# A change to a kernel

A Trainium2 kernel in Tile for eight cores. Each change is traced through the code before it is run; then its result is given, and at the end why.

## The inputs

From the reference program:

~~~python
kernel_name = 'mk_hybrid_d1_jaxref_r4_0f58e4'
~~~

The reference program's inputs, by name, type and shape, before any split over the cores:

~~~text
L0_attn_a_x: bfloat16 [32, 512, 256]
L0_attn_a_ln1_g: bfloat16 [256]
L0_attn_a_ln1_b: bfloat16 [256]
L0_attn_a_w_qkv: bfloat16 [256, 768]
L0_attn_a_b_qkv: bfloat16 [768]
L0_attn_a_w_out: bfloat16 [256, 256]
L0_attn_a_b_out: bfloat16 [256]
L0_attn_a_ln2_g: bfloat16 [256]
L0_attn_a_ln2_b: bfloat16 [256]
L0_attn_a_w1: bfloat16 [256, 1024]
L0_attn_a_b1: bfloat16 [1024]
L0_attn_a_w2: bfloat16 [1024, 256]
L0_attn_a_b2: bfloat16 [256]
L0_attn_b_Wq: bfloat16 [256, 256]
L0_attn_b_bq: bfloat16 [256]
L0_attn_b_Wk: bfloat16 [256, 256]
L0_attn_b_bk: bfloat16 [256]
L0_attn_b_Wv: bfloat16 [256, 256]
L0_attn_b_bv: bfloat16 [256]
L0_attn_b_Wo: bfloat16 [256, 256]
L0_attn_b_bo: bfloat16 [256]
L0_ffn_expert_embeddings: bfloat16 [8, 256]
L0_ffn_first_linear: bfloat16 [8, 512, 256]
L0_ffn_second_linear: bfloat16 [8, 256, 512]
~~~

## The kernel

This version passes the check below. Parts that the changes do not touch are left out, as marked.

~~~python
import numpy as np
import ml_dtypes
from concourse import mybir
import concourse.bass as bass
from concourse.ap import dram_disjoint_views
BF = mybir.dt.bfloat16
F32 = mybir.dt.float32
U32 = mybir.dt.uint32
I32 = mybir.dt.int32
ACT = mybir.ActivationFunctionType
ALU = mybir.AluOpType
AX = mybir.AxisListType
EPS = 1e-5
G8 = [list(range(8))]
CAP = 2048.0
def input_shard_spec():
    return {}
def _consts():
    bf = ml_dtypes.bfloat16
    i = np.arange(128)
    ident = np.eye(128, dtype=np.float32).astype(bf)
    tri = (i[:, None] <= i[None, :]).astype(np.float32).astype(bf)
# ... lines 23 to 25 left out
    cmask = cm.reshape(128, 512).astype(bf)
# ... lines 27 to 39 left out
    hma = np.zeros((128, 8), np.float32)
# ... lines 41 to 48 left out
    def g(r, k):
        return 8 * k + (r if k % 2 == 0 else 7 - r)
    gm = np.zeros((8, 48), np.float32)
    for c in range(8):
        for r in range(8):
            for k in range(2):
                for k2 in range(2):
                    gm[c, k * 16 + r * 2 + k2] = 1.0 if g(r, k2) < g(c, k) else 0.0
            gm[c, 32 + r] = 1.0 if g(r, 2) < g(c, 2) else 0.0
            gm[c, 40 + r] = 1.0 if g(r, 3) < g(c, 3) else 0.0
    return dict(ident=ident, tri=tri, cmask=cmask, alibi=alibi, gm=gm,
                small=np.concatenate([hma, hmb, qcb], 1))
def bc(ap, n, axis):
    v = ap.unsqueeze(axis)
    shp = list(v.shape)
    shp[axis] = n
    return v.broadcast_to(shp)
def kernel(tc, ins, outs):
    nc = tc.nc
    out = outs[0]
    I = {k[3:]: v[tuple(slice(None) for _ in v.shape)] for k, v in ins.items()}
    C = _consts()
    D = {k: nc.inline_tensor(v, "cst_" + k) for k, v in C.items()}
# ... lines 72 to 74 left out
    with es:
        wp = es.enter_context(tc.sbuf_pool(name="wp", bufs=1))
        t1 = es.enter_context(tc.sbuf_pool(name="t1", bufs=1))
        t2 = es.enter_context(tc.sbuf_pool(name="t2", bufs=2))
        t4 = es.enter_context(tc.sbuf_pool(name="t4", bufs=4))
        mo = es.enter_context(tc.sbuf_pool(name="mo", bufs=2))
        t3 = es.enter_context(tc.sbuf_pool(name="t3", bufs=3))
        mo4 = es.enter_context(tc.sbuf_pool(name="mo4", bufs=4))
        pmm = es.enter_context(tc.psum_pool(name="pmm", bufs=2))
        psc = es.enter_context(tc.psum_pool(name="psc", bufs=2))
        pac = es.enter_context(tc.psum_pool(name="pac", bufs=1))
        ppo = es.enter_context(tc.psum_pool(name="ppo", bufs=1))
        def mmt(shape, dt=F32):
            return pmm.tile(shape, dt, name="mm", tag="mm")
        def sct():
            return psc.tile([128, 2, 512], F32, name="sc", tag="sc")
        def act_(shape, dt=F32):
            return pac.tile(shape, dt, name="ac", tag="ac")
        def pot(shape, dt=F32):
            return ppo.tile(shape, dt, name="po", tag="po")
        xin = wp.tile([128, 16, 256], BF, name="xin")
        engs = [nc.sync, nc.scalar]
        def xload(k):
            off = (pid + 8 * k) if k % 2 == 0 else (8 * k + 7 - pid)
            nc.sync.dma_start(out=xin[:, 4 * k:4 * k + 4, :],
                              in_=I["attn_a_x"][bass.ds(off, 1), :, :].rearrange("a (t p) c -> p (a t) c", p=128))
        def load(name, shape, src, eng=nc.scalar, dt=BF):
            t = wp.tile(shape, dt, name=name)
            eng.dma_start(out=t[:], in_=src)
            return t
        xload(0)
        ident = load("ident", [128, 128], D["ident"][:, :])
        colsb = wp.tile([128, 32], BF, name="colsb")
        nc.vector.memset(colsb[:], 0.0)
        ncol = [0]
        def colload(src, n, eng=nc.scalar):
            c0 = ncol[0]
            ncol[0] += n
            eng.dma_start(out=colsb[:, c0:c0 + n], in_=src.rearrange("(k p) -> p k", p=128))
            return c0
        cols = wp.tile([128, 32], F32, name="cols")
        with nc.allow_non_contiguous_dma(reason="tiny bias columns"):
            c_g1 = colload(I["attn_a_ln1_g"], 2)
            c_b1 = colload(I["attn_a_ln1_b"], 2)
            c_qk = colload(I["attn_a_b_qkv"][0:512], 4)
            wqkv = load("wqkv", [128, 2, 768], I["attn_a_w_qkv"].rearrange("(k p) n -> p k n", p=128), eng=nc.sync)
            nc.vector.tensor_copy(cols[:, 0:8], colsb[:, 0:8])
            small = load("small", [128, 13], D["small"][:, :], dt=F32)
            cmask = load("cmask", [128, 512], D["cmask"][:, :])
            xload(1)
            c_g2 = colload(I["attn_a_ln2_g"], 2)
            c_b2 = colload(I["attn_a_ln2_b"], 2)
            c_f1 = colload(I["attn_a_b1"], 8)
            c_bq = ncol[0]
            c_bk = c_bq + 4
            for a in range(4):
                for (c0, nm) in ((c_bq, "attn_b_bq"), (c_bk, "attn_b_bk")):
                    nc.sync.dma_start(out=colsb[32 * a:32 * a + 16, c0:c0 + 4],
                                      in_=I[nm].rearrange("(g a d) -> a d g", g=4, a=4)[a])
            c_bv = c_bk + 4
            nc.sync.dma_start(out=colsb[:, c_bv:c_bv + 2], in_=I["attn_b_bv"].rearrange("(k p) -> p k", p=128))
            nc.vector.tensor_copy(cols[:, 8:32], colsb[:, 8:32])
        hma, hmb, qcb = small[:, 0:8], small[:, 8:12], small[:, 12:13]
        bva = wp.tile([128, 256], BF, name="bva")
        nc.scalar.dma_start(out=bva[:], in_=bc(I["attn_a_b_qkv"][512:768], 128, 0))
        brow = wp.tile([1, 3, 256], BF, name="brow")
        nc.scalar.dma_start(out=brow[:, 0, :], in_=bc(I["attn_a_b_out"], 1, 0))
        nc.scalar.dma_start(out=brow[:, 1, :], in_=bc(I["attn_a_b2"], 1, 0))
        nc.scalar.dma_start(out=brow[:, 2, :], in_=bc(I["attn_b_bo"], 1, 0))
        ones = wp.tile([128, 128], BF, name="ones")
        nc.vector.memset(ones[:], 1.0)
        wo_a = wp.tile([128, 2, 256], BF, name="wo_a")
        for par in range(2):
            nc.scalar.dma_start(out=wo_a[:, par, :],
                                in_=I["attn_a_w_out"].rearrange("(hp r d) c -> r hp d c", r=2, d=16)[par])
        w1 = load("w1", [128, 2, 1024], I["attn_a_w1"].rearrange("(k p) n -> p k n", p=128))
        w2 = load("w2", [128, 8, 256], I["attn_a_w2"].rearrange("(k p) n -> p k n", p=128))
        tri = load("tri", [128, 128], D["tri"][:, :])
        embn = load("embn", [8, 256], I["ffn_expert_embeddings"][:, :])
        gmt = wp.tile([128, 48], F32, name="gmt")
        nc.sync.dma_start(out=gmt[:], in_=D["gm"][bass.ds(pid, 1), :].broadcast_to([128, 48]))
        xload(2)
        xload(3)
        negh = wp.tile([128, 4], F32, name="negh")
        nc.vector.memset(negh[:], -0.5)
        econ = wp.tile([128, 4], F32, name="econ")
        nc.vector.memset(econ[:], 2.718281828459045)
        iot = wp.tile([128, 8], F32, name="iot")
        nc.gpsimd.iota(iot[:], pattern=[[1, 8]], base=0, channel_multiplier=0, allow_small_or_imprecise_dtypes=True)
        X = wp.tile([128, 16, 256], F32, name="X")
        W1T = wp.tile([128, 8, 2, 512], BF, name="W1T")
        W2T = wp.tile([128, 8, 4, 256], BF, name="W2T")
        embT = wp.tile([128, 2, 8], BF, name="embT")
        wqk = wp.tile([128, 2, 2, 16, 32], BF, name="wqk")
        wv_b = wp.tile([128, 2, 256], BF, name="wv_b")
        wo_b = wp.tile([128, 2, 256], BF, name="wo_b")
        kadd = wp.tile([128, 4, 512], BF, name="kadd")
        qadd = wp.tile([128, 4], F32, name="qadd")
        SA, SB = 352, 160
        NA, NB = 8 * SA, 8 * SB
        xs = [[nc.dram_tensor("moe_xs%d%d" % (i, j), [n, 256], BF, kind="Internal") for j, n in enumerate((NA, NB))] for i in range(2)]
        ys = [[nc.dram_tensor("moe_ys%d%d" % (i, j), [n, 256], BF, kind="Internal") for j, n in enumerate((NA, NB))] for i in range(2)]
        hs = [[nc.dram_tensor("moe_hs%d%d" % (i, j), [512, 256], BF, kind="Internal") for j in range(4)] for i in range(2)]
        def late_consts():
            pe_ = mmt([128, 2, 8], BF)
            for kc in range(2):
                nc.tensor.transpose(pe_[:, kc, :], embn[:, kc * 128:(kc + 1) * 128], ident[0:8, 0:8])
            nc.vector.tensor_copy(embT[:], pe_[:])
            zt = wp.tile([128, 256], BF, name="zt")
            nc.gpsimd.memset(zt[:], 0.0)
            for i in range(2):
                for j, n in enumerate((NA, NB)):
                    nc.sync.dma_start(out=xs[i][j].rearrange("(p j) c -> p j c", p=128), in_=bc(zt[:], n // 128, 1))
            yield
        def b_consts():
            nc.sync.dma_start(out=wv_b[:], in_=I["attn_b_Wv"].rearrange("(k p) n -> p k n", p=128))
            nc.sync.dma_start(out=wo_b[:], in_=I["attn_b_Wo"].rearrange("(k p) n -> p k n", p=128))
            nc.sync.dma_start(out=kadd[:], in_=D["alibi"][:, :, :])
            nc.gpsimd.memset(wqk[:], 0.0)
            for i, nm in enumerate(("Wq", "Wk")):
                ws = t2.tile([128, 2, 256], BF, name="ws", tag="yt")
                nc.sync.dma_start(out=ws[:], in_=I["attn_b_" + nm].rearrange("(k p) n -> p k n", p=128))
                for kc in range(2):
                    nc.gpsimd.tensor_copy(wqk[:, i, kc, :, 0:16], ws[:, kc, :].rearrange("p (h d) -> p h d", d=16))
                yield
            for g in range(4):
                nc.gpsimd.tensor_scalar(kadd[:, g, :], kadd[:, g, :], cols[:, c_bk + g:c_bk + g + 1], None, op0=ALU.add)
                yield
            nc.vector.tensor_scalar(qadd[:], cols[:, c_bq:c_bq + 4], qcb, None, op0=ALU.add)
            pb = act_([1, 256])
            for kc in range(2):
                nc.tensor.matmul(pb[:], colsb[:, c_bv + kc:c_bv + kc + 1], wo_b[:, kc, :], start=kc == 0, stop=False)
            nc.tensor.matmul(pb[:], ones[0:1, 0:1], brow[:, 2, :], start=False, stop=True)
            bvr = wp.tile([1, 2, 256], BF, name="bvr")
            nc.vector.tensor_copy(bvr[:, 0, :], pb[:])
            nc.vector.tensor_tensor(bvr[:, 1, :], pb[:], bvr[:, 0, :], op=ALU.subtract)
            B3.append(bvr)
            yield
        B3 = []
        def prep_expert(e):
            s1 = t2.tile([128, 4, 256], BF, name="s1", tag="xg")
            nc.sync.dma_start(out=s1[:], in_=I["ffn_first_linear"][e].rearrange("(c p) h -> p c h", p=128))
            s2 = t2.tile([128, 2, 512], BF, name="s2", tag="yt")
            nc.sync.dma_start(out=s2[:], in_=I["ffn_second_linear"][e].rearrange("(c p) i -> p c i", p=128))
            p1 = mmt([128, 2, 512], BF)
            for hc in range(2):
                for ic in range(4):
                    nc.tensor.transpose(p1[:, hc, ic * 128:(ic + 1) * 128], s1[:, ic, hc * 128:(hc + 1) * 128], ident[:])
            nc.scalar.copy(W1T[:, e], p1[:])
            yield
            p2 = mmt([128, 4, 256], BF)
            for hc in range(2):
                for ic in range(4):
                    nc.tensor.transpose(p2[:, ic, hc * 128:(hc + 1) * 128], s2[:, hc, ic * 128:(ic + 1) * 128], ident[:])
            nc.vector.tensor_copy(W2T[:, e], p2[:])
            yield
        def weave(main, n_main, fillers):
            total = sum(n for _, n in fillers)
            chain = (s for gen, _ in fillers for s in gen)
            done = 0
            for i, _ in enumerate(main):
                want = total * (i + 1) // n_main
                while done < want:
                    if next(chain, "end") == "end":
                        break
                    done += 1
            for _ in chain:
                pass
        def run(*gens):
            for gen in gens:
                for _ in gen:
                    pass
        def stats(src4, tag):
            st = t2.tile([128, 4, 6], F32, name="st" + tag)
            mv = mo4.tile([128, 4, 2], F32, name="mv" + tag)
            for t in range(4):
                nc.vector.bn_stats(st[:, t, :], src4[:, t, :])
                nc.vector.bn_aggr(mv[:, t, :], st[:, t, :])
            return mv
        def rsq(var, tag):
            a = t2.tile([128, 4], F32, name="rs_" + tag)
            nc.vector.tensor_scalar(a[:], var, EPS, None, op0=ALU.add)
            r = mo4.tile([128, 4], F32, name="rr_" + tag)
            nc.gpsimd.tensor_tensor(r[:], a[:], negh[:], op=ALU.pow)
            return r
        def norm(src4, m, r, tag):
            h = t2.tile([128, 4, 256], BF, name="h" + tag)
            for t in range(4):
                nc.vector.tensor_scalar(h[:, t, :], src4[:, t, :], m[:, t:t + 1], r[:, t:t + 1],
                                        op0=ALU.subtract, op1=ALU.mult)
            return h
        def transT(src):
            pt = mmt([128, 2, 512], BF)
            for kc in range(2):
                for t in range(4):
                    nc.tensor.transpose(pt[:, kc, t * 128:(t + 1) * 128], src[:, t, kc * 128:(kc + 1) * 128], ident[:])
            return pt
        def scaled_T(h, gcol, bcol, tag):
            hT = t2.tile([128, 2, 512], BF, name=tag)
            pt = transT(h)
            nc.vector.tensor_scalar(hT[:, 0, :], pt[:, 0, :], cols[:, gcol:gcol + 1], cols[:, bcol:bcol + 1],
                                    op0=ALU.mult, op1=ALU.add)
            nc.scalar.activation(hT[:, 1, :], pt[:, 1, :], ACT.Identity, bias=cols[:, bcol + 1:bcol + 2],
                                 scale=cols[:, gcol + 1:gcol + 2])
            return hT
        class St:
            pass
        L1 = [St() for _ in range(4)]
        L3 = [St() for _ in range(4)]
        def qb_half(s, hf):
            QB = t2.tile([128, 2, 4, 8, 64], BF, name="QB", tag="QB")
            for g in range(2):
                for h in range(8):
                    nc.vector.tensor_scalar(QB[:, g, :, h, :], s.qt[:, g, hf * 256:hf * 256 + 256].rearrange("p (b q) -> p b q", q=64),
                                            hma[:, h:h + 1], None, op0=ALU.mult)
            s.QB.append(QB)
        def front1(k):
            s = L1[k]
            x4 = xin[:, 4 * k:4 * k + 4, :]
            s.mv = mv = stats(x4, "a")
            s.r1 = r1 = rsq(mv[:, :, 1], "a")
            yield
            v2 = t2.tile([128, 4], F32, name="v2")
            nc.vector.tensor_mul(v2[:], r1[:], r1[:])
            nc.vector.tensor_mul(v2[:], v2[:], mv[:, :, 1])
            r2 = rsq(v2[:], "b")
            rr = t2.tile([128, 4], F32, name="rr")
            nc.vector.tensor_mul(rr[:], r1[:], r2[:])
            h = norm(x4, mv[:, :, 0], rr, "a")
            yield
            hT = scaled_T(h, c_g1, c_b1, "hT")
            s.KT = KT = t2.tile([128, 2, 576], BF, name="KT")
            nc.gpsimd.memset(KT[:, :, 0:64], 0.0)
            s.qt = t2.tile([128, 2, 512], BF, name="qt1")
            s.QB = []
            yield
            for g in range(2):
                pq = mmt([128, 512])
                for kc in range(2):
                    nc.tensor.matmul(pq[:], wqkv[:, kc, g * 128:(g + 1) * 128], hT[:, kc, :], start=kc == 0, stop=kc == 1)
                nc.scalar.activation(s.qt[:, g, :], pq[:], ACT.Identity, bias=cols[:, c_qk + g:c_qk + g + 1])
                yield
                pk = mmt([128, 512])
                for kc in range(2):
                    nc.tensor.matmul(pk[:], wqkv[:, kc, 256 + g * 128:256 + (g + 1) * 128], hT[:, kc, :], start=kc == 0, stop=kc == 1)
                nc.scalar.activation(KT[:, g, 64:576], pk[:], ACT.Identity, bias=cols[:, c_qk + 2 + g:c_qk + 3 + g])
                yield
            s.VA = VA = t2.tile([128, 4, 8, 33], BF, name="VA")
            s.VS = VS = t2.tile([128, 4, 8, 33], BF, name="VS")
            nc.gpsimd.memset(VA[:, :, :, 16], 1.0)
            nc.gpsimd.memset(VS[0:64, 0], 0.0)
            nc.gpsimd.memset(VS[0:64, 0, :, 16], 1.0)
            for t in range(4):
                pv = act_([128, 256])
                for kc in range(2):
                    nc.tensor.matmul(pv[:], hT[:, kc, t * 128:(t + 1) * 128], wqkv[:, kc, 512:768], start=kc == 0, stop=kc == 1)
                pv4 = pv[:].rearrange("p (h r d) -> p r h d", r=2, d=16)
                bv4 = bva[:].rearrange("p (h r d) -> p r h d", r=2, d=16)
                nc.vector.tensor_tensor(VA[:, t, :, 0:16], pv4[:, 0], bv4[:, 0], op=ALU.add)
                nc.vector.tensor_tensor(VA[:, t, :, 17:33], pv4[:, 1], bv4[:, 1], op=ALU.add)
                yield
            nc.sync.dma_start(out=VS[64:128, :], in_=VA[0:64, :])
            nc.sync.dma_start(out=VS[0:64, 1:4], in_=VA[64:128, 0:3])
            qb_half(s, 0)
            yield
        N_F1 = 12
        def main1(k):
            s = L1[k]
            s.R = R = t2.tile([128, 8, 8, 16], BF, name="Ra")
            for b in range(8):
                if b == 2:
                    qb_half(s, 1)
                QB = s.QB[b // 4]
                S = sct()
                for g in range(2):
                    nc.tensor.matmul(S[:, g, :], ident[:], cmask[:], start=True, stop=False)
                    nc.tensor.matmul(S[:, g, :], s.KT[:, g, b * 64:b * 64 + 128], QB[:, g, b % 4].rearrange("p h q -> p (h q)"),
                                     start=False, stop=True)
                Pt = t2.tile([128, 2, 512], BF, name="Pt", tag="P")
                nc.scalar.activation(Pt[:], S[:], ACT.Exp)
                po = pot([128, 8, 33]) if b % 2 == 0 else act_([128, 8, 33])
                V = s.VS[:, b // 2] if b % 2 == 0 else s.VA[:, b // 2]
                for hp in range(8):
                    nc.tensor.matmul(po[:, hp, :], Pt[:, hp // 4, (hp % 4) * 128:(hp % 4) * 128 + 128], V[:, hp, :], start=True, stop=True)
                rc = t2.tile([128, 8], F32, name="rca")
                nc.vector.reciprocal(rc[:], po[:, :, 16])
                nc.vector.tensor_tensor(R[0:64, b], po[0:64, :, 0:16], bc(rc[0:64], 16, 2), op=ALU.mult)
                nc.vector.tensor_tensor(R[64:128, b], po[64:128, :, 17:33], bc(rc[64:128], 16, 2), op=ALU.mult)
                yield
        def back1(k):
            s = L1[k]
            x4 = xin[:, 4 * k:4 * k + 4, :]
            X4 = X[:, 4 * k:4 * k + 4, :]
            xp = t1.tile([128, 4, 256], F32, name="xp")
            for t in range(4):
                nc.gpsimd.tensor_scalar(xp[:, t, :], x4[:, t, :], s.mv[:, t, 0:1], s.r1[:, t:t + 1],
                                        op0=ALU.subtract, op1=ALU.mult)
            pt = mmt([128, 8, 128], BF)
            for b in range(8):
                nc.tensor.transpose(pt[:, b, :], s.R[:, b].rearrange("p h d -> p (h d)"), ident[:])
            OT = t2.tile([128, 2, 512], BF, name="OT")
            nc.vector.tensor_copy(OT[:, 0, :].rearrange("p (b q) -> p b q", q=64), pt[:, :, 0:64])
            nc.scalar.copy(OT[:, 1, :].rearrange("p (b q) -> p b q", q=64), pt[:, :, 64:128])
            yield
            x2 = xp
            for t in range(4):
                pj = act_([128, 256])
                for par in range(2):
                    nc.tensor.matmul(pj[:], OT[:, par, t * 128:(t + 1) * 128], wo_a[:, par, :], start=par == 0, stop=False)
                nc.tensor.matmul(pj[:], ones[0:1, :], brow[:, 0, :], start=False, stop=True)
                nc.vector.tensor_tensor(x2[:, t, :], pj[:], xp[:, t, :], op=ALU.add)
                yield
            mv = stats(x2, "c")
            r = rsq(mv[:, :, 1], "c")
            h = norm(x2, mv[:, :, 0], r, "a")
            for t in range(4):
                nc.gpsimd.tensor_tensor(X4[:, t, :], x2[:, t, :], x4[:, t, :], op=ALU.add)
            yield
            h2T = scaled_T(h, c_g2, c_b2, "hT")
            yield
            G = [t3.tile([128, 4, 512], BF, name="G", tag="G") for _ in range(2)]
            for ic in range(8):
                pg = mmt([128, 512])
                for kc in range(2):
                    nc.tensor.matmul(pg[:], w1[:, kc, ic * 128:(ic + 1) * 128], h2T[:, kc, :], start=kc == 0, stop=kc == 1)
                nc.scalar.activation(G[ic // 4][:, ic % 4, :], pg[:], ACT.Gelu, bias=cols[:, c_f1 + ic:c_f1 + ic + 1])
            yield
            for t in range(4):
                pf = act_([128, 256])
                for ic in range(8):
                    nc.tensor.matmul(pf[:], G[ic // 4][:, ic % 4, t * 128:(t + 1) * 128], w2[:, ic, :], start=ic == 0, stop=False)
                nc.tensor.matmul(pf[:], ones[0:1, :], brow[:, 1, :], start=False, stop=True)
                nc.vector.tensor_tensor(X4[:, t, :], pf[:], X4[:, t, :], op=ALU.add)
                yield
        N_B1 = 12
        def front3(k):
            s = L3[k]
            X4 = X[:, 4 * k:4 * k + 4, :]
            mv = stats(X4, "a")
            r = rsq(mv[:, :, 1], "a")
            h = norm(X4, mv[:, :, 0], r, "a")
            yield
            hT = t2.tile([128, 2, 512], BF, name="hT")
            pt = transT(h)
            nc.scalar.copy(hT[:, 0, :], pt[:, 0, :])
            nc.vector.tensor_copy(hT[:, 1, :], pt[:, 1, :])
            yield
            s.QK = QK = t2.tile([128, 2, 4, 512], BF, name="QK", tag="QB")
            s.Vb = Vb = t2.tile([128, 4, 16, 17], BF, name="Vb", tag="VA")
            nc.gpsimd.memset(Vb[:, :, :, 16], 1.0)
            def qk(g):
                pq = mmt([128, 512])
                for kc in range(2):
                    nc.tensor.matmul(pq[:], wqk[:, 0, kc, 4 * g:4 * g + 4, :].rearrange("p h d -> p (h d)"), hT[:, kc, :], start=kc == 0, stop=kc == 1)
                nc.vector.tensor_scalar(QK[:, 0, g, :], pq[:], qadd[:, g:g + 1], None, op0=ALU.add)
                pk = mmt([128, 512])
                for kc in range(2):
                    nc.tensor.matmul(pk[:], wqk[:, 1, kc, 4 * g:4 * g + 4, :].rearrange("p h d -> p (h d)"), hT[:, kc, :], start=kc == 0, stop=kc == 1)
                nc.vector.tensor_tensor(QK[:, 1, g, :], pk[:], kadd[:, g, :], op=ALU.add)
            qk(0)
            yield
            for t in range(4):
                pv = act_([128, 256])
                for kc in range(2):
                    nc.tensor.matmul(pv[:], hT[:, kc, t * 128:(t + 1) * 128], wv_b[:, kc, :], start=kc == 0, stop=kc == 1)
                nc.vector.tensor_copy(Vb[:, t, :, 0:16], pv[:].rearrange("p (h d) -> p h d", d=16))
                yield
            for g in range(1, 4):
                qk(g)
                yield
        N_F3 = 10
        def mask3(s, g):
            QM = t3.tile([128, 4, 512], BF, name="QM", tag="G")
            for a in range(4):
                nc.vector.tensor_scalar(QM[:, a, :], s.QK[:, 0, g, :], hmb[:, a:a + 1], None, op0=ALU.mult)
            s.QM.append(QM)
        def main3(k):
            s = L3[k]
            s.Ob = Ob = t2.tile([128, 4, 256], BF, name="Ob", tag="VS")
            s.QM = []
            mask3(s, 0)
            for g in range(4):
                po = pot([128, 4, 4, 17])
                for a in range(4):
                    if a == 2 and g < 3:
                        mask3(s, g + 1)
                    QM = s.QM[g]
                    Pt = t2.tile([128, 4, 512], BF, name="Pb", tag="P")
                    for c in range(2):
                        S = sct()
                        for j in range(2):
                            kt = 2 * c + j
                            nc.tensor.matmul(S[:, j, :], s.QK[:, 1, g, kt * 128:(kt + 1) * 128], QM[:, a, :], start=True, stop=True)
                        nc.scalar.activation(Pt[:, 2 * c:2 * c + 2, :], S[:], ACT.Exp)
                    for q in range(4):
                        for kt in range(4):
                            nc.tensor.matmul(po[:, q, a, :], Pt[:, kt, q * 128:(q + 1) * 128], s.Vb[:, kt, 4 * g + a, :], start=kt == 0, stop=kt == 3)
                    yield
                rc = t2.tile([128, 4, 4], F32, name="rcb")
                nc.vector.reciprocal(rc[:], po[:, :, :, 16])
                for q in range(4):
                    nc.vector.tensor_tensor(Ob[:, q, 64 * g:64 * g + 64].rearrange("p (a d) -> p a d", d=16), po[:, q, :, 0:16],
                                            bc(rc[:, q, :], 16, 2), op=ALU.mult)
        def back3(k):
            s = L3[k]
            X4 = X[:, 4 * k:4 * k + 4, :]
            pt = transT(s.Ob)
            OT = t2.tile([128, 2, 512], BF, name="OT")
            nc.vector.tensor_copy(OT[:], pt[:])
            yield
            bvr = B3[0]
            for t in range(4):
                pj = act_([128, 256])
                for kc in range(2):
                    nc.tensor.matmul(pj[:], OT[:, kc, t * 128:(t + 1) * 128], wo_b[:, kc, :], start=kc == 0, stop=False)
                nc.tensor.matmul(pj[:], ones[0:1, :], bvr[:, 0, :], start=False, stop=False)
                nc.tensor.matmul(pj[:], ones[0:1, :], bvr[:, 1, :], start=False, stop=True)
                nc.vector.tensor_tensor(X4[:, t, :], pj[:], X4[:, t, :], op=ALU.add)
                yield
        N_B3 = 5
        class Moe:
            pass
        def moe_begin(mi):
            M = Moe()
            M.mi = mi
            M.cnt = mo.tile([128, 4, 8], F32, name="cnt")
            M.wk, M.cum, M.idx, M.oh, M.lpos = ([None] * 4 for _ in range(5))
            M.wsp = [None] * 4
            M.sc = [[], []]
            M.flb = mo.tile([128, 4], BF, name="flb")
            M.fli = mo.tile([128, 6], I32, name="fli")
            return M
        def route(M, k):
# ... lines 508 to 512 left out
            h = t2.tile([128, 4, 256], BF, name="hm")
            xn = t1.tile([128, 4, 256], F32, name="xn")
            lo = t1.tile([128, 4, 256], BF, name="lo")
# ... lines 516 to 521 left out
            hT = t1.tile([128, 2, 512], BF, name="hTm")
            loT = t1.tile([128, 2, 512], BF, name="loT")
# ... lines 524 to 533 left out
            lg = t2.tile([128, 4, 8], F32, name="lg")
            nc.vector.tensor_copy(lg[:], pl[:])
            yield
            m8 = t2.tile([128, 4, 8], F32, name="m8")
            ix = t2.tile([128, 4, 8], U32, name="ix")
# ... lines 539 to 541 left out
            ixf = t2.tile([128, 4, 2], F32, name="ixf")
            nc.vector.tensor_copy(ixf[:], ix[:, :, 0:2])
            dd = t2.tile([128, 4], F32, name="dd")
            nc.vector.tensor_sub(dd[:], m8[:, :, 1], m8[:, :, 0])
            ee = t2.tile([128, 4], F32, name="ee")
            nc.gpsimd.tensor_tensor(ee[:], econ[:], dd[:], op=ALU.pow)
            oh = mo4.tile([128, 2, 4, 8], F32, name="oh")
# ... lines 549 to 552 left out
            dn = t2.tile([128, 4], F32, name="dn")
            nc.vector.tensor_scalar(dn[:], ee[:], 1.0, None, op0=ALU.add)
            pr = t2.tile([128, 4, 2], F32, name="pr")
            nc.vector.reciprocal(pr[:, :, 0], dn[:])
            nc.vector.tensor_mul(pr[:, :, 1], pr[:, :, 0], ee[:])
            onp = t2.tile([128, 4, 2], F32, name="onp")
            nc.vector.tensor_scalar(onp[:], pr[:], 0.0, None, op0=ALU.is_gt)
            wk = mo4.tile([128, 4, 8], F32, name="wk")
            tmp = t2.tile([128, 4, 8], F32, name="tmpw")
# ... lines 562 to 564 left out
            on = t2.tile([128, 4, 8], BF, name="on")
# ... lines 566 to 574 left out
            cum = mo4.tile([128, 4, 8], F32, name="cum")
# ... lines 576 to 582 left out
        def slots(M, k, h, cum, oh, ixf, onp):
            S = SA if k < 2 else SB
            j = 0 if k < 2 else 1
            lc = mo4.tile([128, 4, 8], F32, name="lc")
# ... lines 587 to 591 left out
            pp = t2.tile([128, 2, 4, 8], F32, name="pp")
            nc.vector.tensor_tensor(pp[:], oh[:], bc(lc[:], 2, 1), op=ALU.mult)
            ps_ = t2.tile([128, 2, 4], F32, name="ps_")
            nc.vector.tensor_reduce(ps_[:], pp[:], axis=AX.X, op=ALU.add)
            inb = mo4.tile([128, 2, 4], F32, name="inb")
            nc.vector.tensor_scalar(inb[:], ps_[:], float(S), None, op0=ALU.is_le)
            nc.vector.tensor_tensor(inb[:], inb[:], onp[:].rearrange("p t s -> p s t"), op=ALU.mult)
            fi = t2.tile([128, 2, 4], F32, name="fi")
            nc.vector.scalar_tensor_tensor(fi[:], ixf[:].rearrange("p t s -> p s t"), float(S), ps_[:], op0=ALU.mult, op1=ALU.add)
            fs = t2.tile([128, 2, 4], F32, name="fs")
            nc.vector.tensor_scalar(fs[:], inb[:], -100000.0, 99999.0, op0=ALU.mult, op1=ALU.add)
            nc.vector.tensor_add(fs[:], fs[:], fi[:])
            si = t2.tile([128, 2, 4], U32, name="si")
# ... lines 605 to 607 left out
            gi = mo4.tile([128, 2, 4], U32, name="gi")
# ... lines 609 to 618 left out
        N_R = 10
        def gather_counts(M, src, n, name):
            ev = mo.tile([128, 8, n], F32, name=name)
            with tc.collective(replica_groups=G8, shared_outs=[ev[:]], sems=1) as cc:
                (recv,) = cc.sems
                inc = cc.remote_dma_broadcast_einops(ev[:], src, remote_sem=recv, repeat="R p f -> S p R f")
                cc.wait_inc(recv, inc, acquire=[ev[:]])
            return ev
        def live(M, k, ofs):
# ... lines 628 to 631 left out
            if k < 3:
                pp = t2.tile([128, 2, 4, 8], F32, name="pp")
                nc.vector.tensor_tensor(pp[:], M.oh[k][:], bc(wk[:], 2, 1), op=ALU.mult)
                wsp = mo4.tile([128, 2, 4], F32, name="wsp")
# ... lines 636 to 639 left out
                fl = t2.tile([128, 1], F32, name="fl")
                nc.vector.tensor_reduce(fl[:], wk[:].rearrange("p t e -> p (t e)"), axis=AX.X, op=ALU.max)
                nc.vector.tensor_scalar(M.flb[:, k:k + 1], fl[:], 0.0, None, op0=ALU.is_gt)
        def flags(M, k0, k1):
            pf = act_([128, 4])
            nc.tensor.matmul(pf[:, k0:k1], ones[:], M.flb[:, k0:k1], start=True, stop=True)
            nc.vector.tensor_copy(M.fli[:, k0:k1], pf[:, k0:k1])
            with nc.allow_low_precision(reason="integer counts"):
                nc.vector.tensor_reduce(M.fli[:, 4 + k0 // 2:5 + k0 // 2], pf[:, k0:k1], axis=AX.X, op=ALU.add)
        def exchange01(M):
            M.ev = ev = gather_counts(M, M.cnt[:, 0:2, :].rearrange("p k e -> p (k e)"), 16, "ev01")
            yield
            evv = ev[:].rearrange("p r (k e) -> p e (r k)", e=8)
            for k in range(2):
                of8 = t2.tile([128, 8, 16], F32, name="of8")
                nc.vector.tensor_tensor(of8[:], evv, bc(gmt[:, 16 * k:16 * k + 16], 8, 1), op=ALU.mult)
                ofs = t2.tile([128, 8], F32, name="ofs")
                nc.vector.tensor_reduce(ofs[:], of8[:], axis=AX.X, op=ALU.add)
                live(M, k, ofs[:])
                yield
            M.tot = mo.tile([128, 8], F32, name="tot")
            nc.vector.tensor_reduce(M.tot[:], evv, axis=AX.X, op=ALU.add)
            flags(M, 0, 2)
            yield
        def exchange2(M):
            ev = gather_counts(M, M.cnt[:, 2, :], 8, "ev2")
            yield
            evv = ev[:].rearrange("p r e -> p e r")
            of8 = t2.tile([128, 8, 8], F32, name="of8")
            nc.vector.tensor_tensor(of8[:], evv, bc(gmt[:, 32:40], 8, 1), op=ALU.mult)
            ofs = t2.tile([128, 8], F32, name="ofs")
            nc.vector.tensor_reduce(ofs[:], of8[:], axis=AX.X, op=ALU.add)
            nc.vector.tensor_add(ofs[:], ofs[:], M.tot[:])
            live(M, 2, ofs[:])
            s2 = t2.tile([128, 8], F32, name="s2t")
            nc.vector.tensor_reduce(s2[:], evv, axis=AX.X, op=ALU.add)
            nc.vector.tensor_add(M.tot[:], M.tot[:], s2[:])
            al = t2.tile([128, 1], F32, name="al")
            nc.vector.tensor_reduce(al[:], M.tot[:], axis=AX.X, op=ALU.min)
            nc.vector.tensor_scalar(M.flb[:, 3:4], al[:], CAP, None, op0=ALU.is_lt)
            flags(M, 2, 4)
            yield
        N_X1, N_X2 = 4, 2
        def expert(M, j, e):
            mi = M.mi
            S = (SA, SB)[j]
            nt, rem = S // 128, S % 128
            r0 = e * S
            xg = t2.tile([128, 3, 256], BF, name="xg", tag="xg")
# ... lines 689 to 695 left out
            xT = t2.tile([128, 2, S], BF, name="xT", tag="xT")
            nc.vector.tensor_copy(xT[:], pt[:])
            yield
            HT = t2.tile([128, 4, S], BF, name="HTs", tag="HT")
# ... lines 700 to 710 left out
            yt = t2.tile([128, 3, 256], BF, name="yt", tag="yt")
# ... lines 712 to 723 left out
        N_E = 6
        def experts(M, j, es_, busy_act=False):
            for e in es_:
                M.busy_act = busy_act
                for _ in expert(M, j, e):
                    yield
                    M.busy_act = busy_act
        def dense(M, k):
            X4 = X[:, 4 * k:4 * k + 4, :]
            h = t2.tile([128, 4, 256], BF, name="hm")
            nc.sync.dma_start(out=h[:], in_=hs[M.mi][k].rearrange("(t p) c -> p t c", p=128))
            hT = t1.tile([128, 2, 512], BF, name="hTm")
            pt = transT(h)
            nc.vector.tensor_copy(hT[:], pt[:])
            with tc.For_i(0, 8) as e:
                HT = t3.tile([128, 4, 512], BF, name="HTr", tag="G")
# ... lines 740 to 744 left out
                for t in range(4):
# ... lines 746 to 748 left out
                    wcol = t2.tile([128, 1], F32, name="wcol")
                    nc.vector.tensor_copy(wcol[:], M.wk[k][:, t, bass.ds(e, 1)])
                    nc.vector.scalar_tensor_tensor(X4[:, t, :], py[:], wcol[:], X4[:, t, :], op0=ALU.mult, op1=ALU.add)
        def flag(M, c):
            return nc.values_load(M.fli[0:1, c:c + 1], min_val=0, max_val=256, skip_runtime_bounds_check_because="sum of at most two counts of at most 128")
        def rare01(M):
            with tc.If(flag(M, 4) > 0):
                for k in range(2):
                    with tc.If(flag(M, k) > 0):
                        dense(M, k)
        def rare23(M):
            with tc.If(flag(M, 5) > 0):
                with tc.If(flag(M, 2) > 0):
                    dense(M, 2)
                with tc.If(flag(M, 3) > 0):
                    run(route(M, 3))
                    ev = gather_counts(M, M.cnt[:, 3, :], 8, "ev2")
                    of8 = t2.tile([128, 8, 8], F32, name="of8")
                    nc.vector.tensor_tensor(of8[:], ev[:].rearrange("p r e -> p e r"), bc(gmt[:, 40:48], 8, 1), op=ALU.mult)
                    ofs = t2.tile([128, 8], F32, name="ofs")
                    nc.vector.tensor_reduce(ofs[:], of8[:], axis=AX.X, op=ALU.add)
                    nc.vector.tensor_add(ofs[:], ofs[:], M.tot[:])
                    live(M, 3, ofs[:])
                    dense(M, 3)
        def combine(M, k):
            gi = M.idx[k][0]
            j = 0 if k < 2 else 1
            for t in range(4):
                for s in range(2):
                    yg = mo4.tile([128, 256], BF, name="yg")
                    nc.gpsimd.indirect_dma_start(yg[:], None, ys[M.mi][j][:, :], bass.IndirectOffsetOnAxis(ap=gi[:, s, t:t + 1], axis=0))
                    nc.vector.scalar_tensor_tensor(X[:, 4 * k + t, :], yg[:], M.wsp[k][:, s, t:t + 1], X[:, 4 * k + t, :], op0=ALU.mult, op1=ALU.add)
                    yield
        N_C = 8
        def output(k):
            for hf in range(2):
                yo = t2.tile([128, 512], BF, name="yo")
                nc.vector.tensor_copy(yo[:], X[:, 4 * k + 2 * hf:4 * k + 2 * hf + 2, :].rearrange("p t c -> p (t c)"))
                ya = t2.tile([128, 8, 512], BF, name="ya", tag="QB")
                with tc.collective(replica_groups=G8, shared_outs=[ya[:]], sems=1) as cc:
                    (recv,) = cc.sems
                    inc = cc.remote_dma_broadcast_einops(ya[:], yo[:], remote_sem=recv, repeat="R p f -> S p R f")
                    cc.wait_inc(recv, inc, acquire=[ya[:]])
                for r in range(8):
                    g = 8 * k + (r if k % 2 == 0 else 7 - r)
                    engs[r % 2].dma_start(out=out[g, 256 * hf:256 * hf + 256, :].rearrange("(t p) c -> p t c", p=128),
                                          in_=ya[:, r, :].rearrange("p (t c) -> p t c", c=256))
        M = moe_begin(0)
        M2 = moe_begin(1)
        run(front1(0))
        weave(main1(0), 8, [(front1(1), N_F1), (late_consts(), 1)] + [(prep_expert(e), 2) for e in range(4)])
        weave(main1(1), 8, [(back1(0), N_B1), (front1(2), N_F1), (route(M, 0), N_R), (prep_expert(4), 2)])
        weave(main1(2), 8, [(back1(1), N_B1), (front1(3), N_F1), (route(M, 1), N_R)] + [(prep_expert(e), 2) for e in range(5, 8)])
        weave(main1(3), 8, [(back1(2), N_B1), (exchange01(M), N_X1), (b_consts(), 8), (experts(M, 0, range(0, 5)), 5 * N_E)])
        weave(experts(M, 0, range(5, 8)), 3 * N_E, [(back1(3), N_B1), (route(M, 2), N_R)])
        rare01(M)
        run(combine(M, 0), front3(0))
        weave(main3(0), 16, [(exchange2(M), N_X2), (combine(M, 1), N_C), (front3(1), N_F3), (experts(M, 1, range(8)), 8 * N_E)])
        rare23(M)
        weave(main3(1), 16, [(back3(0), N_B3), (combine(M, 2), N_C), (route(M2, 0), N_R), (front3(2), N_F3)])
        weave(main3(2), 16, [(back3(1), N_B3), (route(M2, 1), N_R), (front3(3), N_F3), (exchange01(M2), N_X1), (experts(M2, 0, range(2), True), 2 * N_E)])
        weave(main3(3), 16, [(back3(2), N_B3), (route(M2, 2), N_R), (exchange2(M2), N_X2), (experts(M2, 0, range(2, 8), True), 6 * N_E)])
        weave(back3(3), N_B3, [(experts(M2, 1, range(0, 4)), 4 * N_E)])
        rare01(M2)
        rare23(M2)
        run(combine(M2, 0))
        output(3)
        output(0)
        run(combine(M2, 1))
        output(1)
        run(experts(M2, 1, range(4, 8)))
        run(combine(M2, 2))
        output(2)
~~~

## The check

Each version is built for the chip and then run in the instruction-level simulator with its race detector on. The run must end, and the outputs must be finite and agree with the reference within bounds. A version can fail by a data race, a semaphore race, a deadlock, NaN or inf, wrong values, a read of memory that it has not written, or a refusal by the build. The simulator fills memory that was never written with NaN and refuses most reads of bytes that still belong to an earlier tile. Tile gives a tile its slot at its first write; tiles of one tag take their slots in the order in which the code first writes them, while other ready work may be reordered; a deadlock over slots is found when the kernel is built.

## Change 1, to the kernel above

~~~diff
--- before.py
+++ after.py
@@ -98,12 +98,12 @@
             off = (pid + 8 * k) if k % 2 == 0 else (8 * k + 7 - pid)
             nc.sync.dma_start(out=xin[:, 4 * k:4 * k + 4, :],
                               in_=I["attn_a_x"][bass.ds(off, 1), :, :].rearrange("a (t p) c -> p (a t) c", p=128))
-        def load(name, shape, src, eng=nc.scalar, dt=BF):
+        def load(name, shape, src, eng=nc.sync, dt=BF):
             t = wp.tile(shape, dt, name=name)
             eng.dma_start(out=t[:], in_=src)
             return t
         xload(0)
-        ident = load("ident", [128, 128], D["ident"][:, :])
+        ident = load("ident", [128, 128], D["ident"][:, :], eng=nc.scalar)
         colsb = wp.tile([128, 32], BF, name="colsb")
         nc.vector.memset(colsb[:], 0.0)
         ncol = [0]
@@ -119,12 +119,14 @@
             c_qk = colload(I["attn_a_b_qkv"][0:512], 4)
             wqkv = load("wqkv", [128, 2, 768], I["attn_a_w_qkv"].rearrange("(k p) n -> p k n", p=128), eng=nc.sync)
             nc.vector.tensor_copy(cols[:, 0:8], colsb[:, 0:8])
-            small = load("small", [128, 13], D["small"][:, :], dt=F32)
-            cmask = load("cmask", [128, 512], D["cmask"][:, :])
+            small = load("small", [128, 13], D["small"][:, :], dt=F32, eng=nc.scalar)
+            cmask = load("cmask", [128, 512], D["cmask"][:, :], eng=nc.scalar)
             xload(1)
-            c_g2 = colload(I["attn_a_ln2_g"], 2)
-            c_b2 = colload(I["attn_a_ln2_b"], 2)
-            c_f1 = colload(I["attn_a_b1"], 8)
+            xload(2)
+            xload(3)
+            c_g2 = colload(I["attn_a_ln2_g"], 2, nc.sync)
+            c_b2 = colload(I["attn_a_ln2_b"], 2, nc.sync)
+            c_f1 = colload(I["attn_a_b1"], 8, nc.sync)
             c_bq = ncol[0]
             c_bk = c_bq + 4
             for a in range(4):
@@ -134,18 +136,20 @@
             c_bv = c_bk + 4
             nc.sync.dma_start(out=colsb[:, c_bv:c_bv + 2], in_=I["attn_b_bv"].rearrange("(k p) -> p k", p=128))
             nc.vector.tensor_copy(cols[:, 8:32], colsb[:, 8:32])
+        hmq = wp.tile([128, 8, 64], BF, name="hmq")
+        nc.vector.tensor_copy(hmq[:], bc(small[:, 0:8], 64, 2))
         hma, hmb, qcb = small[:, 0:8], small[:, 8:12], small[:, 12:13]
         bva = wp.tile([128, 256], BF, name="bva")
-        nc.scalar.dma_start(out=bva[:], in_=bc(I["attn_a_b_qkv"][512:768], 128, 0))
+        nc.sync.dma_start(out=bva[:], in_=bc(I["attn_a_b_qkv"][512:768], 128, 0))
         brow = wp.tile([1, 3, 256], BF, name="brow")
-        nc.scalar.dma_start(out=brow[:, 0, :], in_=bc(I["attn_a_b_out"], 1, 0))
-        nc.scalar.dma_start(out=brow[:, 1, :], in_=bc(I["attn_a_b2"], 1, 0))
-        nc.scalar.dma_start(out=brow[:, 2, :], in_=bc(I["attn_b_bo"], 1, 0))
+        nc.sync.dma_start(out=brow[:, 0, :], in_=bc(I["attn_a_b_out"], 1, 0))
+        nc.sync.dma_start(out=brow[:, 1, :], in_=bc(I["attn_a_b2"], 1, 0))
+        nc.sync.dma_start(out=brow[:, 2, :], in_=bc(I["attn_b_bo"], 1, 0))
         ones = wp.tile([128, 128], BF, name="ones")
         nc.vector.memset(ones[:], 1.0)
         wo_a = wp.tile([128, 2, 256], BF, name="wo_a")
         for par in range(2):
-            nc.scalar.dma_start(out=wo_a[:, par, :],
+            nc.sync.dma_start(out=wo_a[:, par, :],
                                 in_=I["attn_a_w_out"].rearrange("(hp r d) c -> r hp d c", r=2, d=16)[par])
         w1 = load("w1", [128, 2, 1024], I["attn_a_w1"].rearrange("(k p) n -> p k n", p=128))
         w2 = load("w2", [128, 8, 256], I["attn_a_w2"].rearrange("(k p) n -> p k n", p=128))
@@ -153,8 +157,6 @@
         embn = load("embn", [8, 256], I["ffn_expert_embeddings"][:, :])
         gmt = wp.tile([128, 48], F32, name="gmt")
         nc.sync.dma_start(out=gmt[:], in_=D["gm"][bass.ds(pid, 1), :].broadcast_to([128, 48]))
-        xload(2)
-        xload(3)
         negh = wp.tile([128, 4], F32, name="negh")
         nc.vector.memset(negh[:], -0.5)
         econ = wp.tile([128, 4], F32, name="econ")
@@ -228,18 +230,19 @@
                     nc.tensor.transpose(p2[:, ic, hc * 128:(hc + 1) * 128], s2[:, hc, ic * 128:(ic + 1) * 128], ident[:])
             nc.vector.tensor_copy(W2T[:, e], p2[:])
             yield
-        def weave(main, n_main, fillers):
-            total = sum(n for _, n in fillers)
-            chain = (s for gen, _ in fillers for s in gen)
-            done = 0
+        def weave(main, n_main, *chains):
+            state = [[sum(n for _, n in c), 0, (x for gen, _ in c for x in gen)] for c in chains]
             for i, _ in enumerate(main):
-                want = total * (i + 1) // n_main
-                while done < want:
-                    if next(chain, "end") == "end":
-                        break
-                    done += 1
-            for _ in chain:
-                pass
+                for st in state:
+                    want = st[0] * (i + 1) // n_main
+                    while st[1] < want:
+                        if next(st[2], "end") == "end":
+                            st[1] = st[0]
+                            break
+                        st[1] += 1
+            alive = [st[2] for st in state]
+            while alive:
+                alive = [c for c in alive if next(c, "end") != "end"]
         def run(*gens):
             for gen in gens:
                 for _ in gen:
@@ -284,23 +287,27 @@
         def qb_half(s, hf):
             QB = t2.tile([128, 2, 4, 8, 64], BF, name="QB", tag="QB")
             for g in range(2):
-                for h in range(8):
-                    nc.vector.tensor_scalar(QB[:, g, :, h, :], s.qt[:, g, hf * 256:hf * 256 + 256].rearrange("p (b q) -> p b q", q=64),
-                                            hma[:, h:h + 1], None, op0=ALU.mult)
+                q4 = s.qt[:, g, hf * 256:hf * 256 + 256].rearrange("p (b q) -> p b q", q=64)
+                nc.vector.tensor_tensor(QB[:, g], bc(q4, 8, 2), hmq[:].unsqueeze(1).broadcast_to([128, 4, 8, 64]), op=ALU.mult)
             s.QB.append(QB)
-        def front1(k):
+        def pre1(k):
             s = L1[k]
             x4 = xin[:, 4 * k:4 * k + 4, :]
-            s.mv = mv = stats(x4, "a")
-            s.r1 = r1 = rsq(mv[:, :, 1], "a")
-            yield
+            s.mv = mv = stats(x4, "a1")
+            s.r1 = r1 = rsq(mv[:, :, 1], "a1")
             v2 = t2.tile([128, 4], F32, name="v2")
             nc.vector.tensor_mul(v2[:], r1[:], r1[:])
             nc.vector.tensor_mul(v2[:], v2[:], mv[:, :, 1])
             r2 = rsq(v2[:], "b")
-            rr = t2.tile([128, 4], F32, name="rr")
-            nc.vector.tensor_mul(rr[:], r1[:], r2[:])
-            h = norm(x4, mv[:, :, 0], rr, "a")
+            s.rr = mo4.tile([128, 4], F32, name="rr")
+            nc.vector.tensor_mul(s.rr[:], r1[:], r2[:])
+            s.nmr = mo4.tile([128, 4], F32, name="nmr")
+            nc.vector.scalar_tensor_tensor(s.nmr[:], mv[:, :, 0], -1.0, r1[:], op0=ALU.mult, op1=ALU.mult)
+            yield
+        def front1(k):
+            s = L1[k]
+            x4 = xin[:, 4 * k:4 * k + 4, :]
+            h = norm(x4, s.mv[:, :, 0], s.rr, "a")
             yield
             hT = scaled_T(h, c_g1, c_b1, "hT")
             s.KT = KT = t2.tile([128, 2, 576], BF, name="KT")
@@ -337,7 +344,7 @@
             nc.sync.dma_start(out=VS[0:64, 1:4], in_=VA[64:128, 0:3])
             qb_half(s, 0)
             yield
-        N_F1 = 12
+        N_F1 = 11
         def main1(k):
             s = L1[k]
             s.R = R = t2.tile([128, 8, 8, 16], BF, name="Ra")
@@ -352,7 +359,7 @@
                                      start=False, stop=True)
                 Pt = t2.tile([128, 2, 512], BF, name="Pt", tag="P")
                 nc.scalar.activation(Pt[:], S[:], ACT.Exp)
-                po = pot([128, 8, 33]) if b % 2 == 0 else act_([128, 8, 33])
+                po = pot([128, 8, 33])
                 V = s.VS[:, b // 2] if b % 2 == 0 else s.VA[:, b // 2]
                 for hp in range(8):
                     nc.tensor.matmul(po[:, hp, :], Pt[:, hp // 4, (hp % 4) * 128:(hp % 4) * 128 + 128], V[:, hp, :], start=True, stop=True)
@@ -365,10 +372,6 @@
             s = L1[k]
             x4 = xin[:, 4 * k:4 * k + 4, :]
             X4 = X[:, 4 * k:4 * k + 4, :]
-            xp = t1.tile([128, 4, 256], F32, name="xp")
-            for t in range(4):
-                nc.gpsimd.tensor_scalar(xp[:, t, :], x4[:, t, :], s.mv[:, t, 0:1], s.r1[:, t:t + 1],
-                                        op0=ALU.subtract, op1=ALU.mult)
             pt = mmt([128, 8, 128], BF)
             for b in range(8):
                 nc.tensor.transpose(pt[:, b, :], s.R[:, b].rearrange("p h d -> p (h d)"), ident[:])
@@ -376,19 +379,19 @@
             nc.vector.tensor_copy(OT[:, 0, :].rearrange("p (b q) -> p b q", q=64), pt[:, :, 0:64])
             nc.scalar.copy(OT[:, 1, :].rearrange("p (b q) -> p b q", q=64), pt[:, :, 64:128])
             yield
-            x2 = xp
+            x2 = t1.tile([128, 4, 256], F32, name="x2")
             for t in range(4):
                 pj = act_([128, 256])
                 for par in range(2):
                     nc.tensor.matmul(pj[:], OT[:, par, t * 128:(t + 1) * 128], wo_a[:, par, :], start=par == 0, stop=False)
                 nc.tensor.matmul(pj[:], ones[0:1, :], brow[:, 0, :], start=False, stop=True)
-                nc.vector.tensor_tensor(x2[:, t, :], pj[:], xp[:, t, :], op=ALU.add)
+                nc.vector.scalar_tensor_tensor(x2[:, t, :], x4[:, t, :], s.r1[:, t:t + 1], pj[:], op0=ALU.mult, op1=ALU.add)
                 yield
             mv = stats(x2, "c")
             r = rsq(mv[:, :, 1], "c")
             h = norm(x2, mv[:, :, 0], r, "a")
             for t in range(4):
-                nc.gpsimd.tensor_tensor(X4[:, t, :], x2[:, t, :], x4[:, t, :], op=ALU.add)
+                nc.vector.scalar_tensor_tensor(X4[:, t, :], x2[:, t, :], s.nmr[:, t:t + 1], x4[:, t, :], op0=ALU.add, op1=ALU.add)
             yield
             h2T = scaled_T(h, c_g2, c_b2, "hT")
             yield
@@ -795,27 +798,26 @@
                                           in_=ya[:, r, :].rearrange("p (t c) -> p t c", c=256))
         M = moe_begin(0)
         M2 = moe_begin(1)
-        run(front1(0))
-        weave(main1(0), 8, [(front1(1), N_F1), (late_consts(), 1)] + [(prep_expert(e), 2) for e in range(4)])
-        weave(main1(1), 8, [(back1(0), N_B1), (front1(2), N_F1), (route(M, 0), N_R), (prep_expert(4), 2)])
-        weave(main1(2), 8, [(back1(1), N_B1), (front1(3), N_F1), (route(M, 1), N_R)] + [(prep_expert(e), 2) for e in range(5, 8)])
-        weave(main1(3), 8, [(back1(2), N_B1), (exchange01(M), N_X1), (b_consts(), 8), (experts(M, 0, range(0, 5)), 5 * N_E)])
-        weave(experts(M, 0, range(5, 8)), 3 * N_E, [(back1(3), N_B1), (route(M, 2), N_R)])
+        run(pre1(0), front1(0))
+        weave(main1(0), 8, [(pre1(1), 1), (front1(1), N_F1)], [(pre1(2), 1), (pre1(3), 1), (late_consts(), 1)] + [(prep_expert(e), 2) for e in range(4)])
+        weave(main1(1), 8, [(back1(0), N_B1), (route(M, 0), N_R)], [(front1(2), N_F1), (prep_expert(4), 2), (prep_expert(5), 2)])
+        weave(main1(2), 8, [(back1(1), N_B1), (route(M, 1), N_R)], [(front1(3), N_F1), (prep_expert(6), 2), (prep_expert(7), 2)])
+        weave(main1(3), 8, [(experts(M, 0, range(8)), 8 * N_E)], [(exchange01(M), N_X1), (b_consts(), 8)])
         rare01(M)
-        run(combine(M, 0), front3(0))
-        weave(main3(0), 16, [(exchange2(M), N_X2), (combine(M, 1), N_C), (front3(1), N_F3), (experts(M, 1, range(8)), 8 * N_E)])
+        weave(back1(2), N_B1, [(combine(M, 0), N_C)], [(back1(3), N_B1)])
+        weave(route(M, 2), N_R, [(front3(0), N_F3)])
+        weave(main3(0), 16, [(exchange2(M), N_X2), (experts(M, 1, range(8)), 8 * N_E)], [(combine(M, 1), N_C), (front3(1), N_F3)])
         rare23(M)
-        weave(main3(1), 16, [(back3(0), N_B3), (combine(M, 2), N_C), (route(M2, 0), N_R), (front3(2), N_F3)])
-        weave(main3(2), 16, [(back3(1), N_B3), (route(M2, 1), N_R), (front3(3), N_F3), (exchange01(M2), N_X1), (experts(M2, 0, range(2), True), 2 * N_E)])
-        weave(main3(3), 16, [(back3(2), N_B3), (route(M2, 2), N_R), (exchange2(M2), N_X2), (experts(M2, 0, range(2, 8), True), 6 * N_E)])
-        weave(back3(3), N_B3, [(experts(M2, 1, range(0, 4)), 4 * N_E)])
+        weave(main3(1), 16, [(back3(0), N_B3), (route(M2, 0), N_R)], [(combine(M, 2), N_C), (front3(2), N_F3)])
+        weave(main3(2), 16, [(back3(1), N_B3), (route(M2, 1), N_R), (exchange01(M2), N_X1)], [(front3(3), N_F3), (experts(M2, 0, range(2), True), 2 * N_E)])
+        weave(main3(3), 16, [(back3(2), N_B3), (route(M2, 2), N_R), (exchange2(M2), N_X2)], [(experts(M2, 0, range(2, 8), True), 6 * N_E)])
         rare01(M2)
+        weave(back3(3), N_B3, [(experts(M2, 1, range(0, 2)), 2 * N_E)], [(combine(M2, 0), N_C)])
         rare23(M2)
-        run(combine(M2, 0))
         output(3)
         output(0)
+        run(experts(M2, 1, range(2, 8)))
         run(combine(M2, 1))
         output(1)
-        run(experts(M2, 1, range(4, 8)))
         run(combine(M2, 2))
         output(2)
~~~

### Trace

1. The hunks in order.
 - `load` defaults to `nc.sync`. Some loads, `colload` calls, `bva`, `brow` and `wo_a` change queue, and `xload(2)` and `xload(3)` move earlier.
 - New `hmq` [128,8,64] BF in `wp`, copied from `small[:, 0:8]`.
 - `weave` takes several chains, all advanced after each main step.
 - `qb_half` becomes one `tensor_tensor` per `g`.
 - `front1` splits into `pre1` (tags `sta1`, `mva1`, `rs_a1`, `rr_a1`, `rr`, `nmr`) and an 11-step `front1`.
 - `main1` uses only `pot` (tag `po`, bufs 1).
 - `back1` drops `xp` on gpsimd. `x2` is now a `t1` tile (bufs 1), and the mean term moves to `s.nmr`.
 - The driver regroups the weaves. Among the new ones is `weave(back1(2), N_B1, [(combine(M, 0), N_C)], [(back1(3), N_B1)])`.

2. Loads. Does any moved read lose its writer? `hmq` reads `small`, whose `load("small", ...)` stands above it. `colsb[:, 8:32]` is still copied after the three moved `colload` calls and the `bq`/`bk`/`bv` DMAs. Tile derives the waits from tile accesses, so the change of queue carries no ordering. This is closed by the unchanged `nc.vector.tensor_copy(cols[:, 8:32], colsb[:, 8:32])` standing last.

3. `qb_half`. `q4` is [128,4,64], and `bc(q4, 8, 2)` makes it [128,4,8,64]. `hmq[:].unsqueeze(1)` broadcasts to [128,4,8,64], and `QB[:, g]` is [128,4,8,64]. All three are SBUF bf16, and the product has the same indices `(b,h,q)` as before. Rounding the mask to bf16 depends on `hma` values in left-out lines of `_consts`; nothing printed shows a loss.

4. `pre1` and `back1` arithmetic. `nmr = -mean*r1`. The old `xp` was `(x-mean)*r1`; the new `x2 = x*r1 + pj` differs from the old one by a per-row constant. `stats(x2, "c")` and `norm` subtract the row mean, so `h` is unaffected. `X4 = (x2 + nmr) + x4` restores the constant. In the `x2` write only `pj` lies in PSUM, one PSUM tensor input, which the Trainium skill's PSUM page allows on VectorE. `rr`, `nmr`, `rr_a1` and `mva1` are in `mo4` with 4 slots for four calls, so each `k` keeps its own.

5. `weave` counts. `front1` yields after norm (1), after `KT`/`qt` (2), four in the `g` loop (6), four in the `t` loop (10) and at the end (11). `N_F1 = 11` agrees. In `main1(1)` the second chain totals 15, so step 11 falls when `15*(i+1)//8 >= 11`, that is i=5. `QB` for k=2 is then written after b=5. Its slot was the first half of k=1, last read at b=3. The second half of k=1 holds the other slot, so two slots suffice.

6. `Ra` (t2, 2 slots). `back1(2)` now runs after `main1(3)`. The k=2 and k=3 tiles are both live, and those of k=0 and k=1 were read by `back1(0)` and `back1(1)` in earlier weaves. Exactly two are live, which fits.

7. `main1(3)` with `experts(M, 0, range(8))` beside `exchange01`. The weights for experts 6 and 7 are prepared in `main1(2)`. Whether `expert` needs anything from the exchange is in left-out lines; the visible consumer of the `live` results is `combine`, which comes later.

8. Now `weave(back1(2), N_B1, ..., [(back1(3), N_B1)])`. Both generators take 12 steps, so `want = 12*(i+1)//12 = i+1`: each main step is followed by the same step of `back1(3)`.
 - i=0: `back1(2)` does its transposes and `OT`; `back1(3)` does the same. `mm` and `OT` have two slots each. `combine` gets `8*1//12 = 0` steps.
 - i=1: `back1(2)` runs t=0: `pj` into `ac`, then `x2[:, 0]` is written. This is the first write of x2 for k=2, and it takes the one `x2` slot of `t1`. Then `back1(3)` runs t=0: its `pj` into `ac`, then its own `x2[:, 0]`, the first write of a second `x2` tile.
 - i=2: `back1(2)` runs t=1, `pj` into `ac` again, and so on.

9. Can the second `x2` wait harmlessly? It needs the k=2 `x2` released. The last readers of that tile are `norm(x2, ...)` and the `X4` writes `nc.vector.scalar_tensor_tensor(X4[:, t, :], x2[:, t, :], ...)` in step index 5. Those need `stats(x2, "c")`, which reads all four `t`, so k=2 must finish t=1, 2, 3.
 Each of these takes `act_([128, 256])`, tag `ac`, in `pac` with bufs=1. Tiles of tag `ac` are first written in code order: pj(2,0), pj(3,0), pj(2,1), and so on. pj(3,0) therefore takes the only `ac` slot before pj(2,1).

10. Who frees pj(3,0)? Its only reader is `nc.vector.scalar_tensor_tensor(x2[:, t, :], x4[:, t, :], s.r1[:, t:t + 1], pj[:], ...)` for k=3, t=0. That instruction writes the k=3 `x2`, which has no slot. The cycle is: x2(3) waits for the release of x2(2); that release waits for pj(2,1); pj(2,1) waits for the `ac` slot of pj(3,0); pj(3,0) waits for the write of x2(3).

11. Could reordering of ready work break it? Running all of k=2 first would need pj(2,1) ahead of pj(3,0) in tag `ac`, against the code order of first writes. Could x2(3) find another slot? `t1 = es.enter_context(tc.sbuf_pool(name="t1", bufs=1))` gives one per tag, and the name `x2` is created once per call. The cycle stands on every schedule. Before the change `back1(2)` and `back1(3)` were in separate weaves, so their `xp` tiles never overlapped.

12. Second place in the same weave: `G`, tag `G`, `t3` bufs 3. Each `back1` fills two `G` tiles in one step and reads them over the next four, so two interleaved calls would need four. pf(3,0) stands between pf(2,0) and pf(2,1) in `ac` and needs both `G` tiles of k=3, while the second of those needs a `G` of k=2 read by all its `pf` steps. That is another cycle of the same kind, met later.

13. Remaining driver lines. `front3(0)` follows `combine(M, 0)`. `front3(1)` follows `combine(M, 1)` in its chain, and `front3(2)` follows `combine(M, 2)`. `route(M2, 0)` follows `back3(0)`. `combine(M2, 0)` follows `rare01(M2)`. No X order is lost in these. Net new SBUF is roughly 1.5 KiB and the full total cannot be formed from the printed lines.

14. Weighing. Arithmetic, shapes and data order hold in the printed lines. The slot cycle over `x2` and `ac` in the `back1(2)`/`back1(3)` weave is certain on every schedule, and it would be met while the kernel is being built, ahead of anything a run could show. The forecast is a deadlock, with `G` as a second cycle behind it.

Verdict before the run: it deadlocks (chance of passing: 3 in 100).

### Result

The version deadlocked.

~~~text
concourse.bass_interp.DeadlockException: Deadlock detected!
Tile Vb_4933 (needed by I-4934, InstMemset from kernel.py::427) is waiting for a slot of tag 'VA' of pool 't2' (bufs=2); all of that tag's slots are held by Vb_3085, Vb_3888.
Tile ac_2726 (needed by I-2727, InstMatmult from kernel.py::386) is waiting for a slot of tag 'ac' (without tag= or offset=, a tile's tag is its name) of pool 'pac' (bufs=1); all of that tag's slots are held by ac_2721.
Tile x2_2720 (needed by I-2725, InstTensorScalarPtr from kernel.py::388) is waiting for a slot of tag 'x2' (without tag= or offset=, a tile's tag is its name) of pool 't1' (bufs=1); all of that tag's slots are held by x2_2709.
If the tiles on a line above must be live at the same time, raise bufs= for their tag or give some of them another tag.
Core 0, ins I-2728, InstMatmult from kernel.py::386 deadlocked waiting for instruction I-2727, InstMatmult from kernel.py::386 to start in instruction I-2728
Core 0, ins I-2729, InstMatmult from kernel.py::387 deadlocked waiting for instruction I-2728, InstMatmult from kernel.py::386 to start in instruction I-2729
Core 0, ins I-2730, InstTensorScalarPtr from kernel.py::388 deadlocked waiting for instruction I-2729, InstMatmult from kernel.py::387 to complete in instruction I-2730
Core 0, ins I-2737, InstMatmult from kernel.py::386 deadlocked waiting for instruction I-2727, InstMatmult from kernel.py::386 to start in instruction I-2737
Core 0, ins I-2739, InstMatmult from kernel.py::387 deadlocked waiting for instruction I-2738, InstMatmult from kernel.py::386 to start in instruction I-2739
Core 0, ins I-2740, InstTensorScalarPtr from kernel.py::388 deadlocked waiting for instruction I-2739, InstMatmult from kernel.py::387 to complete in instruction I-2740
Core 0, ins I-2740, InstTensorScalarPtr from kernel.py::388 deadlocked waiting for instruction I-2727, Ins
~~~

## Trying a fix

Steps 9 and 10 name this cycle: x2_2720 waits on x2_2709, ac_2726 on ac_2721. Vb_4933 is queued behind it. Step 12's G cycle shares the weave. Separately, chain counts start experts(M2, 0, range(2), True) before route(M2, 1) ends, likely reading unscattered xs rows; that order is mended too.

~~~diff
--- before.py
+++ after.py
@@ -805,10 +805,11 @@
         weave(main1(3), 8, [(experts(M, 0, range(8)), 8 * N_E)], [(exchange01(M), N_X1), (b_consts(), 8)])
         rare01(M)
-        weave(back1(2), N_B1, [(combine(M, 0), N_C)], [(back1(3), N_B1)])
+        weave(back1(2), N_B1, [(combine(M, 0), N_C)])
+        run(back1(3))
         weave(route(M, 2), N_R, [(front3(0), N_F3)])
         weave(main3(0), 16, [(exchange2(M), N_X2), (experts(M, 1, range(8)), 8 * N_E)], [(combine(M, 1), N_C), (front3(1), N_F3)])
         rare23(M)
         weave(main3(1), 16, [(back3(0), N_B3), (route(M2, 0), N_R)], [(combine(M, 2), N_C), (front3(2), N_F3)])
-        weave(main3(2), 16, [(back3(1), N_B3), (route(M2, 1), N_R), (exchange01(M2), N_X1)], [(front3(3), N_F3), (experts(M2, 0, range(2), True), 2 * N_E)])
+        weave(main3(2), 16, [(back3(1), N_B3), (route(M2, 1), N_R), (exchange01(M2), N_X1), (experts(M2, 0, range(2), True), 2 * N_E)], [(front3(3), N_F3)])
         weave(main3(3), 16, [(back3(2), N_B3), (route(M2, 2), N_R), (exchange2(M2), N_X2)], [(experts(M2, 0, range(2, 8), True), 6 * N_E)])
         rare01(M2)
~~~

With back1(3) after back1(2), each x2 and pair of G tiles can be released before the next call needs them, and no bytes are added. The experts of M2 now follow route(M2, 1) in one chain. What remains is a slot or PSUM tile held over a yield in the left-out lines of route or expert, now beside a second chain, and the unknown SBUF total. No printed line shows such a fault, so a pass is likelier. Chance of passing: 77 in 100.

The patched version passed the check.

The run confirms that the deadlock is gone; the patched version was not run on a chip. No run tested the two hunks apart, so the fault in the order of `route(M2, 1)` and the experts is a guess at left-out lines and not proven. The patch cures the deadlock. It gives up the interleaving of `back1(2)` with `back1(3)`, and code order also puts the experts after `exchange01(M2)`, more order than that guess needs.

## Why change 1 failed

The rule that decides it is Tile's slot rule, which the message reports: a tile of a full tag waits until an earlier tile of that tag is released. Before the change `ac` and `xp`, whose place `x2` took, had one slot each as well. `back1(2)` and `back1(3)` stood in separate weaves, so one call had issued all its rows before the other asked for a slot.

On a chip. The build stops while the instructions are being ordered, so no program exists and nothing reaches a chip.

The trace in hindsight. Steps 8 to 10 decided it. The `G` cycle of step 12 recounts correctly (four tiles, three slots, one `ac`); the patched version removes it too, though no run met this cycle.

Step 9 is wrong in one detail: "Those need `stats(x2, "c")`" does not hold for the `X4` writes, which need only `x2`, `nmr` and `x4`. The cycle is unaffected, since each row's write still needs its `pj`.

For the order of work, step 13 checked only X. In the `main3(2)` weave `experts(M2, 0, range(2), True)` starts at i=7 (22*8//16=11), when `route(M2, 1)` has taken 4 of 10 steps and takes its fifth only after that weave step; 19*8//16=9 counts the five of `back3(1)` as well. The experts likely read `xs` before that routing fills it. The scatter is left out, and no run had this order without the deadlock.

Step 7 rested on left-out lines. Its naming of `combine` as the visible consumer of the `live` results is also incomplete: `flags` reads `M.flb`, which `live` writes, and `rare01` branches on the result. No printed line shows `expert` reading either, so the forecast does not change.

To carry over. When two copies of a generator are interleaved step by step, list every tag with fewer slots than the tiles that all copies hold at once (`G` has three slots for two copies, but each copy holds two tiles) and check whether one copy can hold a slot that the other needs before it can release its own. When parallel chains replace one chain, also recount which step a consumer reaches before its producer finishes.
